# Starting the first layer's source-row gathers in the setup block, with a semaphore of their own for the source indices

A Trainium2 kernel in raw Bass, reviewed for correctness before it was run.

## The reference

~~~python
import numpy as np
import jax
import jax.numpy as jnp
def _softmax(x, axis=-1):
    return jax.nn.softmax(x, axis=axis)
def _gelu(x):
    return jax.nn.gelu(x, approximate=True)
def _silu(x):
    return jax.nn.silu(x)
def _sigmoid(x):
    return jax.nn.sigmoid(x)
def _layernorm(x, axis=-1, eps=1e-05):
    m = jnp.mean(x, axis=axis, keepdims=True)
    v = jnp.var(x, axis=axis, keepdims=True)
    return (x - m) / jnp.sqrt(v + eps)
def _scatter_add(tgt, idx, src, axis=0):
    return tgt.at[idx].add(src)
def _segment_sum(src, seg, n):
    return jax.ops.segment_sum(src, seg, n)
kernel_name = 'mk_gnn_resnorm_d4_gnn_r8_901455'
def setup_inputs(seed: int=0):
    np.random.seed(seed)
    _w = jnp.asarray
    def _rec_inputs():
        import jax
        import jax.numpy as jnp
        _gk = jax.random.key(seed)
        x = -0.000202 + 1 * jax.random.normal(jax.random.fold_in(_gk, 1), (6250, 128), jnp.float32)
        _s = jax.random.randint(jax.random.fold_in(_gk, 2), (100000,), 0, 6250, jnp.int32)
        _d = jax.random.randint(jax.random.fold_in(_gk, 3), (100000,), 0, 6250, jnp.int32)
        _loop = jnp.arange(6250, dtype=jnp.int32)
        src = jnp.concatenate([_s, _d, _loop])
        dst = jnp.concatenate([_d, _s, _loop])
        _o = jnp.argsort(dst, stable=True)
        src = src[_o]
        dst = dst[_o]
        edge_attr_128 = 2.93046e-05 + 1.00006 * jax.random.normal(jax.random.fold_in(_gk, 12), (206250, 128), jnp.float32)
        return (x, src, dst, edge_attr_128)
    x, src, dst, edge_attr_128 = _rec_inputs()
    def _L0_gnn_setup():
        import jax, jax.numpy as jnp
        import numpy as np
        N = 6250
        E = 100000
        IN_DIM = 128
        OUT_DIM = 128
        key = jax.random.key(seed)
        k1, k2, k3, k4, k5, k6 = jax.random.split(key, 6)
        x = jax.random.normal(k1, (N, IN_DIM), dtype=jnp.float32)
        edge_index = jax.random.randint(k2, (2, E), 0, N, dtype=jnp.int64)
        bound = 1.0 / np.sqrt(IN_DIM)
        w_self = jax.random.uniform(k3, (OUT_DIM, IN_DIM), minval=-bound, maxval=bound, dtype=jnp.float32)
        b_self = jax.random.uniform(k4, (OUT_DIM,), minval=-bound, maxval=bound, dtype=jnp.float32)
        w_neigh = jax.random.uniform(k5, (OUT_DIM, IN_DIM), minval=-bound, maxval=bound, dtype=jnp.float32)
        b_neigh = jax.random.uniform(k6, (OUT_DIM,), minval=-bound, maxval=bound, dtype=jnp.float32)
        return {'x': x, 'edge_index': edge_index, 'w_self': w_self, 'b_self': b_self, 'w_neigh': w_neigh, 'b_neigh': b_neigh}
    _L0_gnn_all = _L0_gnn_setup()
    _L0_gnn_in = {k: v for k, v in _L0_gnn_all.items() if k in ('w_self', 'b_self', 'w_neigh', 'b_neigh')}
    del _L0_gnn_all
    def _L1_gnn_setup():
        import jax, jax.numpy as jnp
        import numpy as np
        N_NODES = 6250
        N_EDGES = 80000
        N_F = 128
        E_F = 128
        U_F = 64
        HIDDEN = 256
        N_GRAPHS = 64
        def scatter_mean(src, index, dim_size):
            summed = jax.ops.segment_sum(src, index, num_segments=dim_size)
            counts = jax.ops.segment_sum(jnp.ones((src.shape[0],), dtype=src.dtype), index, num_segments=dim_size)
            return summed / jnp.maximum(counts, 1.0)[:, None]
        key = jax.random.key(seed)
        ks = jax.random.split(key, 12)
        s = 0.02
        x = jax.random.normal(ks[0], (N_NODES, N_F), dtype=jnp.float32)
        edge_index = jax.random.randint(ks[1], (2, N_EDGES), 0, N_NODES, dtype=jnp.int64)
        edge_attr = jax.random.normal(ks[2], (N_EDGES, E_F), dtype=jnp.float32)
        u = jax.random.normal(ks[3], (N_GRAPHS, U_F), dtype=jnp.float32)
        batch = jnp.sort(jax.random.randint(ks[4], (N_NODES,), 0, N_GRAPHS, dtype=jnp.int64))
        W1 = jax.random.normal(ks[5], (N_F + E_F, HIDDEN), dtype=jnp.float32) * s
        b1 = jnp.zeros((HIDDEN,), dtype=jnp.float32)
        W2 = jax.random.normal(ks[6], (HIDDEN, HIDDEN), dtype=jnp.float32) * s
        b2 = jnp.zeros((HIDDEN,), dtype=jnp.float32)
        W3 = jax.random.normal(ks[7], (N_F + HIDDEN + U_F, HIDDEN), dtype=jnp.float32) * s
        b3 = jnp.zeros((HIDDEN,), dtype=jnp.float32)
        W4 = jax.random.normal(ks[8], (HIDDEN, N_F), dtype=jnp.float32) * s
        b4 = jnp.zeros((N_F,), dtype=jnp.float32)
        return {'x': x, 'edge_index': edge_index, 'edge_attr': edge_attr, 'u': u, 'batch': batch, 'W1': W1, 'b1': b1, 'W2': W2, 'b2': b2, 'W3': W3, 'b3': b3, 'W4': W4, 'b4': b4}
    _L1_gnn_all = _L1_gnn_setup()
    _L1_gnn_in = {k: v for k, v in _L1_gnn_all.items() if k in ('u', 'W1', 'b1', 'W2', 'b2', 'W3', 'b3', 'W4', 'b4')}
    del _L1_gnn_all
    def _L2_gnn_setup():
        import jax, jax.numpy as jnp
        import numpy as np
        N, E = (1250, 80000)
        IN_DIM, EDGE_DIM, OUT_DIM = (128, 128, 128)
        key = jax.random.key(seed)
        ks = jax.random.split(key, 9)
        s = 0.02
        return {'x': jax.random.normal(ks[0], (N, IN_DIM), dtype=jnp.float32), 'edge_index': jax.random.randint(ks[1], (2, E), 0, N, dtype=jnp.int64), 'edge_attr': jax.random.normal(ks[2], (E, EDGE_DIM), dtype=jnp.float32), 'We': jax.random.normal(ks[3], (EDGE_DIM, IN_DIM), dtype=jnp.float32) * s, 'be': jnp.zeros((IN_DIM,), dtype=jnp.float32), 'W1': jax.random.normal(ks[4], (2 * IN_DIM, OUT_DIM), dtype=jnp.float32) * s, 'b1': jnp.zeros((OUT_DIM,), dtype=jnp.float32), 'W2': jax.random.normal(ks[5], (OUT_DIM, OUT_DIM), dtype=jnp.float32) * s, 'b2': jnp.zeros((OUT_DIM,), dtype=jnp.float32)}
    _L2_gnn_all = _L2_gnn_setup()
    _L2_gnn_in = {k: v for k, v in _L2_gnn_all.items() if k in ('We', 'be', 'W1', 'b1', 'W2', 'b2')}
    del _L2_gnn_all
    def _L3_gnn_setup():
        import jax, jax.numpy as jnp
        import numpy as np
        N_NODES = 12500
        N_EDGES = 200000
        IN_DIM = 128
        OUT_DIM = 32
        HEADS = 4
        NEG_SLOPE = 0.2
        EPS = 1e-16
        def _gat_layer(x, edge_index, W, att_src, att_dst, bias, gamma, beta):
            N = x.shape[0]
            H, C = (att_src.shape[1], att_src.shape[2])
            loop = jnp.arange(N, dtype=edge_index.dtype)
            src = jnp.concatenate([edge_index[0], loop])
            dst = jnp.concatenate([edge_index[1], loop])
            h = (x @ W).reshape(N, H, C)
            a_src = jnp.sum(h * att_src, axis=-1)
            a_dst = jnp.sum(h * att_dst, axis=-1)
            logits = a_src[src] + a_dst[dst]
            logits = jnp.where(logits > 0, logits, NEG_SLOPE * logits)
            seg_max = jax.ops.segment_max(logits, dst, num_segments=N)
            e = jnp.exp(logits - seg_max[dst])
            denom = jax.ops.segment_sum(e, dst, num_segments=N)
            alpha = e / (denom[dst] + EPS)
            msgs = h[src] * alpha[:, :, None]
            out = jax.ops.segment_sum(msgs, dst, num_segments=N)
            out = out.reshape(N, H * C) + bias
            mu = jnp.mean(out, axis=-1, keepdims=True)
            var = jnp.var(out, axis=-1, keepdims=True)
            out = (out - mu) * jax.lax.rsqrt(var + 1e-05) * gamma + beta
            return jax.nn.relu(out)
        key = jax.random.key(seed)
        ks = jax.random.split(key, 8)
        x = jax.random.normal(ks[0], (N_NODES, IN_DIM), dtype=jnp.float32)
        edge_index = jax.random.randint(ks[1], (2, N_EDGES), 0, N_NODES, dtype=jnp.int64)
        glorot = 1.0 / np.sqrt(IN_DIM)
        W = jax.random.uniform(ks[2], (IN_DIM, HEADS * OUT_DIM), dtype=jnp.float32, minval=-glorot, maxval=glorot)
        ga = 1.0 / np.sqrt(OUT_DIM)
        att_src = jax.random.uniform(ks[3], (1, HEADS, OUT_DIM), dtype=jnp.float32, minval=-ga, maxval=ga)
        att_dst = jax.random.uniform(ks[4], (1, HEADS, OUT_DIM), dtype=jnp.float32, minval=-ga, maxval=ga)
        bias = jnp.zeros((HEADS * OUT_DIM,), dtype=jnp.float32)
        gamma = jnp.ones((HEADS * OUT_DIM,), dtype=jnp.float32)
        beta = jnp.zeros((HEADS * OUT_DIM,), dtype=jnp.float32)
        return {'x': x, 'edge_index': edge_index, 'W': W, 'att_src': att_src, 'att_dst': att_dst, 'bias': bias, 'gamma': gamma, 'beta': beta}
    _L3_gnn_all = _L3_gnn_setup()
    _L3_gnn_in = {k: v for k, v in _L3_gnn_all.items() if k in ('W', 'att_src', 'att_dst', 'bias', 'gamma', 'beta')}
    del _L3_gnn_all
    return {'x': x, 'src': src, 'dst': dst, 'edge_attr_128': edge_attr_128, 'L0_gnn_w_self': _L0_gnn_in['w_self'], 'L0_gnn_b_self': _L0_gnn_in['b_self'], 'L0_gnn_w_neigh': _L0_gnn_in['w_neigh'], 'L0_gnn_b_neigh': _L0_gnn_in['b_neigh'], 'L1_gnn_u': _L1_gnn_in['u'], 'L1_gnn_W1': _L1_gnn_in['W1'], 'L1_gnn_b1': _L1_gnn_in['b1'], 'L1_gnn_W2': _L1_gnn_in['W2'], 'L1_gnn_b2': _L1_gnn_in['b2'], 'L1_gnn_W3': _L1_gnn_in['W3'], 'L1_gnn_b3': _L1_gnn_in['b3'], 'L1_gnn_W4': _L1_gnn_in['W4'], 'L1_gnn_b4': _L1_gnn_in['b4'], 'L2_gnn_We': _L2_gnn_in['We'], 'L2_gnn_be': _L2_gnn_in['be'], 'L2_gnn_W1': _L2_gnn_in['W1'], 'L2_gnn_b1': _L2_gnn_in['b1'], 'L2_gnn_W2': _L2_gnn_in['W2'], 'L2_gnn_b2': _L2_gnn_in['b2'], 'L3_gnn_W': _L3_gnn_in['W'], 'L3_gnn_att_src': _L3_gnn_in['att_src'], 'L3_gnn_att_dst': _L3_gnn_in['att_dst'], 'L3_gnn_bias': _L3_gnn_in['bias'], 'L3_gnn_gamma': _L3_gnn_in['gamma'], 'L3_gnn_beta': _L3_gnn_in['beta']}
def reference(x, src, dst, edge_attr_128, L0_gnn_w_self, L0_gnn_b_self, L0_gnn_w_neigh, L0_gnn_b_neigh, L1_gnn_u, L1_gnn_W1, L1_gnn_b1, L1_gnn_W2, L1_gnn_b2, L1_gnn_W3, L1_gnn_b3, L1_gnn_W4, L1_gnn_b4, L2_gnn_We, L2_gnn_be, L2_gnn_W1, L2_gnn_b1, L2_gnn_W2, L2_gnn_b2, L3_gnn_W, L3_gnn_att_src, L3_gnn_att_dst, L3_gnn_bias, L3_gnn_gamma, L3_gnn_beta):
    import jax
    import jax.numpy as jnp
    def _L0_gnn_ref(x, edge_index, w_self, b_self, w_neigh, b_neigh):
        import jax, jax.numpy as jnp
        import numpy as np
        N = 6250
        E = 100000
        IN_DIM = 128
        OUT_DIM = 128
        src = edge_index[0]
        dst = edge_index[1]
        n = x.shape[0]
        agg = jax.ops.segment_sum(x[src], dst, num_segments=n)
        deg = jax.ops.segment_sum(jnp.ones((src.shape[0],), dtype=x.dtype), dst, num_segments=n)
        deg = jnp.maximum(deg, 1.0)[:, None]
        mean_neigh = agg / deg
        return x @ w_self.T + b_self + mean_neigh @ w_neigh.T + b_neigh
    def _L1_gnn_ref(x, edge_index, edge_attr, u, batch, W1, b1, W2, b2, W3, b3, W4, b4):
        import jax, jax.numpy as jnp
        import numpy as np
        N_NODES = 6250
        N_EDGES = 80000
        N_F = 128
        E_F = 128
        U_F = 64
        HIDDEN = 256
        N_GRAPHS = 64
        def scatter_mean(src, index, dim_size):
            summed = jax.ops.segment_sum(src, index, num_segments=dim_size)
            counts = jax.ops.segment_sum(jnp.ones((src.shape[0],), dtype=src.dtype), index, num_segments=dim_size)
            return summed / jnp.maximum(counts, 1.0)[:, None]
        row, col = (edge_index[0], edge_index[1])
        h = jnp.concatenate([x[row], edge_attr], axis=1)
        h = jax.nn.relu(h @ W1 + b1) @ W2 + b2
        agg = scatter_mean(h, col, dim_size=x.shape[0])
        z = jnp.concatenate([x, agg, u[batch]], axis=1)
        return jax.nn.relu(z @ W3 + b3) @ W4 + b4
    def _L2_gnn_ref(x, edge_index, edge_attr, We, be, W1, b1, W2, b2):
        import jax, jax.numpy as jnp
        import numpy as np
        N, E = (1250, 80000)
        IN_DIM, EDGE_DIM, OUT_DIM = (128, 128, 128)
        src, dst = (edge_index[0], edge_index[1])
        num_nodes = x.shape[0]
        edge_emb = edge_attr @ We + be
        edge_agg = jax.ops.segment_sum(edge_emb, dst, num_segments=num_nodes)
        x_comb = jnp.concatenate([x, edge_agg], axis=-1)
        neigh = jax.ops.segment_sum(x_comb[src], dst, num_segments=num_nodes)
        h = x_comb + neigh
        return jax.nn.relu(h @ W1 + b1) @ W2 + b2
    def _L3_gnn_ref(x, edge_index, W, att_src, att_dst, bias, gamma, beta):
        import jax, jax.numpy as jnp
        import numpy as np
        N_NODES = 12500
        N_EDGES = 200000
        IN_DIM = 128
        OUT_DIM = 32
        HEADS = 4
        NEG_SLOPE = 0.2
        EPS = 1e-16
        def _gat_layer(x, edge_index, W, att_src, att_dst, bias, gamma, beta):
            N = x.shape[0]
            H, C = (att_src.shape[1], att_src.shape[2])
            loop = jnp.arange(N, dtype=edge_index.dtype)
            src = jnp.concatenate([edge_index[0], loop])
            dst = jnp.concatenate([edge_index[1], loop])
            h = (x @ W).reshape(N, H, C)
            a_src = jnp.sum(h * att_src, axis=-1)
            a_dst = jnp.sum(h * att_dst, axis=-1)
            logits = a_src[src] + a_dst[dst]
            logits = jnp.where(logits > 0, logits, NEG_SLOPE * logits)
            seg_max = jax.ops.segment_max(logits, dst, num_segments=N)
            e = jnp.exp(logits - seg_max[dst])
            denom = jax.ops.segment_sum(e, dst, num_segments=N)
            alpha = e / (denom[dst] + EPS)
            msgs = h[src] * alpha[:, :, None]
            out = jax.ops.segment_sum(msgs, dst, num_segments=N)
            out = out.reshape(N, H * C) + bias
            mu = jnp.mean(out, axis=-1, keepdims=True)
            var = jnp.var(out, axis=-1, keepdims=True)
            out = (out - mu) * jax.lax.rsqrt(var + 1e-05) * gamma + beta
            return jax.nn.relu(out)
        return _gat_layer(x, edge_index, W, att_src, att_dst, bias, gamma, beta)
    edge_index = jnp.stack([src, dst])
    batch0 = jnp.zeros((6250,), jnp.int32)
    x = _layernorm(x + _L0_gnn_ref(x, edge_index, L0_gnn_w_self, L0_gnn_b_self, L0_gnn_w_neigh, L0_gnn_b_neigh), axis=-1)
    x = _layernorm(x + _L1_gnn_ref(x, edge_index, edge_attr_128, L1_gnn_u, batch0, L1_gnn_W1, L1_gnn_b1, L1_gnn_W2, L1_gnn_b2, L1_gnn_W3, L1_gnn_b3, L1_gnn_W4, L1_gnn_b4), axis=-1)
    x = _layernorm(x + _L2_gnn_ref(x, edge_index, edge_attr_128, L2_gnn_We, L2_gnn_be, L2_gnn_W1, L2_gnn_b1, L2_gnn_W2, L2_gnn_b2), axis=-1)
    x = _layernorm(x + _L3_gnn_ref(x, edge_index, L3_gnn_W, L3_gnn_att_src, L3_gnn_att_dst, L3_gnn_bias, L3_gnn_gamma, L3_gnn_beta), axis=-1)
    return x
_drawn_inputs = setup_inputs
def setup_inputs(seed=0):
    import zlib
    import numpy as np
    out = dict(_drawn_inputs(seed))
    spreads = {'L1_gnn_b1': (0.0, 0.8),
     'L1_gnn_b2': (0.0, 0.8),
     'L1_gnn_b3': (0.0, 0.8),
     'L1_gnn_b4': (0.0, 0.282),
     'L2_gnn_be': (0.0, 0.1),
     'L2_gnn_b1': (0.0, 2.0),
     'L2_gnn_b2': (0.0, 0.372),
     'L3_gnn_bias': (0.0, 0.1),
     'L3_gnn_gamma': (1.0, 0.2),
     'L3_gnn_beta': (0.0, 0.1)}
    factors = {'L0_gnn_b_self': 3.745,
     'L0_gnn_w_neigh': 2.902,
     'L0_gnn_b_neigh': 2.984,
     'L1_gnn_u': 3.344,
     'L1_gnn_W1': 8.0,
     'L1_gnn_W2': 8.0,
     'L1_gnn_W3': 3.277,
     'L3_gnn_att_src': 32.04,
     'L3_gnn_att_dst': 64.0}
    for name, (base, spread) in spreads.items():
        noise = np.random.default_rng([zlib.crc32(name.encode()), seed]).standard_normal(out[name].shape)
        drawn = base * np.exp(spread * noise) if base else spread * noise
        out[name] = jnp.asarray(drawn.astype(out[name].dtype))
    for name, factor in factors.items():
        out[name] = (out[name] * factor).astype(out[name].dtype)
    return out
~~~

## The kernel before

This version passed the check below.

Parts that the change does not touch are left out, as marked.

~~~python
from contextlib import ExitStack
import numpy as np
import concourse.bass as bass
from concourse import mybir
F32 = mybir.dt.float32
I32 = mybir.dt.int32
FR = mybir.dt.float32r
BF = mybir.dt.bfloat16
ALU = mybir.AluOpType
ACT = mybir.ActivationFunctionType
AX = mybir.AxisListType
P = 128
G = 4
BIG = 3.0e38
HROW = 132
HB = 136
def plan(n_nodes, n_edges, n_rand):
    nb = -(-n_nodes // P)
    nt = -(-n_edges // (P * G)) * G
    lo, hi = [], []
    for b in range(nb):
        ends = []
        for d, sign in ((b * P, -1), (min((b + 1) * P, n_nodes), 1)):
            q = d / n_nodes
            mean = d + n_rand * q
            ends.append(mean + sign * (5 * (n_rand * q * (1 - q)) ** 0.5 + 2))
        lo.append(max(0, int(ends[0] // P)))
        hi.append(min(nt, int(-(-ends[1] // P))))
    lo[0], hi[-1] = 0, nt
    first = [min(b for b in range(nb) if lo[b] <= t < hi[b]) for t in range(nt)]
    last = [max(b for b in range(nb) if lo[b] <= t < hi[b]) for t in range(nt)]
    return nb, nt, lo, hi, first, last
class Queues:
    def __init__(self, sems):
# ... lines 35 to 37 left out
        self.seen = {}
    def put(self, eng, make, waits, sem=None, by=1):
        need = []
        for w in waits:
# ... lines 42 to 44 left out
            if self.seen.get((eng, id(s)), 0) < v:
                self.seen[(eng, id(s))] = v
                need.append((s, v))
        sem = sem if sem is not None else self.own[eng]
        self.count[id(sem)] = self.count.get(id(sem), 0) + by
        self.list[eng].append((need, make, sem, by))
        return sem, self.count[id(sem)]
    def emit(self, name, eng):
        for need, make, sem, by in self.list[name]:
            for s, v in need:
                eng.wait_ge(s, v)
            make(eng).then_inc(sem, by)
        self.list[name] = []
    def block(self, nc):
# ... lines 59 to 64 left out
class Chain:
    def __init__(self, nc, sem, own, idle):
        self.nc, self.sem, self.own, self.idle = nc, sem, own, idle
        self.at, self.gone, self.dry = 0, 0, False
        self.eng = {"tensor": nc.tensor, "vector": nc.vector, "scalar": nc.scalar, "gpsimd": nc.gpsimd,
                    "sync": nc.sync}
    def put(self, eng, make, waits, sem=None, by=1):
        e = self.eng[eng]
        if not self.dry:
            e.wait_ge(self.sem, self.at)
        if eng == "gpsimd":
            self.gone = self.gone + 16
            if not self.dry:
                e.sem_inc(self.idle, 1)
                make(e).then_inc(self.own, 16)
                e.wait_ge(self.own, self.gone)
                e.sem_inc(self.sem, 16)
        elif not self.dry:
            make(e).then_inc(self.sem, 16)
        self.at = self.at + 16
    def loop(self, n, body):
# ... lines 86 to 98 left out
def build(nc, n_nodes, n_edges, n_rand, a, out):
    NB, NT, LO, HI, FIRST, LAST = plan(n_nodes, n_edges, n_rand)
    NG = NT // G
    NBP = NB * P
    NRING = 26
    NR0, NR1, NR2 = NRING * HROW // 257, 8, 26
    NEA, NOH, NOHR = 4, 8, 8
    assert max(LAST[t] - FIRST[t] for t in range(NT)) <= 1
    ctx = ExitStack()
    with ctx:
        def sb(name, shape, dt=F32, c=ctx):
            return c.enter_context(nc.sbuf_tensor(name, shape, dt))
        def sem(name):
            return ctx.enter_context(nc.semaphore(name))
        ptab = nc.dram_tensor("ptab", [NBP, 256], F32)
        ytab = nc.dram_tensor("ytab", [NBP, 128], F32)
        htab = nc.dram_tensor("htab", [NBP, HROW], F32)
        rtab = nc.dram_tensor("rtab", [NT * P], F32)
        xg = nc.dram_tensor("xg", [NBP, 128], F32)
        hg = nc.dram_tensor("hg", [NBP, HB], F32)
        ng = nc.dram_tensor("ng", [NBP, 4], F32)
        og = nc.dram_tensor("og", [NBP, 128], F32)
        ring = sb("ring", [P, NRING * G * HROW])
        src = sb("src", [P, NT], I32)
        drel = sb("drel", [P, NT])
        dend = sb("dend", [P, NT])
        xs = sb("xs", [P, NB, P])
        hs = sb("hs", [P, NB, HB])
        nd = sb("nd", [P, NB, 4])
        am = sb("am", [P, NB, 8])
        iota = sb("iota", [P, 256])
        npcol = sb("npcol", [P, NB])
        oh = sb("oh", [P, NOH, 256])
        ident = sb("ident", [P, P])
        ones = sb("ones", [1, P])
        onec = sb("onec", [P, 1])
        epsc = sb("epsc", [P, 1])
        wA = sb("wA", [P, 2, P])
        w1e = sb("w1e", [P, 256])
        w1x = sb("w1x", [P, 256])
        w3 = sb("w3", [P, 3, 256])
        w23 = sb("w23", [P, 2, 256])
        w4 = sb("w4", [P, 2, P])
        l2w1 = sb("l2w1", [P, 2, P])
        l2w2 = sb("l2w2", [P, P])
        wew = sb("wew", [P, P])
        w3l = sb("w3l", [P, HB])
        rows = sb("rows", [1, 1024])
        cols = sb("cols", [P, 16])
        b2w3 = sb("b2w3", [1, 256])
        bew = sb("bew", [P, P])
        l3b = sb("l3b", [P, 3, P])
        tS = sb("tS", [P, 3, P])
        mS = sb("mS", [P, 256])
        hT = sb("hT", [P, 2, P])
        r = sb("r", [P, P])
        xT = sb("xT", [P, P])
        pO = sb("pO", [P, 256])
        indr = sb("indr", [1, P])
        st = sb("st", [P, 6])
        mv = sb("mv", [P, 2])
        sd = sb("sd", [P, 2])
        small = sb("small", [P, 64])
        flag = sb("flag", [P, 8])
        flagi = sb("flagi", [1, 1], I32)
        gidx = sb("gidx", [P, 2], I32)
        bank = [ctx.enter_context(nc.psum_tensor(f"bank{i}", [P, 512], F32)) for i in range(8)]
        A = bank[0:2]
        BT, BO = bank[6], bank[7]
        own = {k: sem(f"s_{k}") for k in ("tensor", "vector", "scalar", "gpsimd", "sync")}
        s_ring = [sem(f"s_ring{i}") for i in range(NRING)]
        s_ea = [sem(f"s_ea{i}") for i in range(NEA)]
        s_rst = [sem(f"s_rst{i}") for i in range(4)]
        s_dst = [sem(f"s_dst{i}") for i in range(3)]
        s_w, s_x, s_idx, s_tab, s_rt, s_out = (sem(f"s_{n}") for n in ("w", "x", "idx", "tab", "rt", "out"))
        s_tick, s_own, s_idle = sem("s_tick"), sem("s_own"), sem("s_idle")
        fast = Queues(own)
        to = [fast]
        def pe(make, *waits):
            return to[0].put("tensor", make, waits)
        def dve(make, *waits):
            return to[0].put("vector", make, waits)
        def act(make, *waits):
            return to[0].put("scalar", make, waits)
        def pool(make, *waits):
            return to[0].put("gpsimd", make, waits)
        def load(o, i, s, *waits):
            return to[0].put("sync", lambda e: e.dma_start(o, i), waits, s, 16)
        def gather(o, table, idx, s, *waits):
            return to[0].put("gpsimd", lambda e: e.indirect_dma_start(
                o, None, table, bass.IndirectOffsetOnAxis(ap=idx, axis=0)), waits, s, 16)
        def mm(o, lhsT, rhs, start, stop, *waits):
            return pe(lambda e: e.matmul(o, lhsT, rhs, start=start, stop=stop), *waits)
        def tr(o, i, *waits):
            n = i.shape[0]
            return pe(lambda e: e.transpose(o, i, ident[0:n, 0:n]), *waits)
        def copy(o, i, *waits):
            return act(lambda e: e.activation(o, i, ACT.Copy), *waits)
        def func(o, i, f, bias, scale, *waits):
            return act(lambda e: e.activation(o, i, f, bias=bias, scale=scale), *waits)
        def tt(o, x, y, op, *waits):
            return dve(lambda e: e.tensor_tensor(o, x, y, op), *waits)
        def ts(o, x, s1, s2, op0, op1, *waits):
            if s2 is None:
                return dve(lambda e: e.tensor_scalar(o, x, s1, None, op0), *waits)
            return dve(lambda e: e.tensor_scalar(o, x, s1, s2, op0, op1), *waits)
        def stt(o, x, s, y, op0, op1, *waits):
            return dve(lambda e: e.scalar_tensor_tensor(out=o, in0=x, scalar=s, in1=y, op0=op0, op1=op1), *waits)
        def reduce(o, x, op, *waits):
            return dve(lambda e: e.tensor_reduce(o, x, AX.X, op), *waits)
        pre = ExitStack()
        w2 = sb("w2", [P, 2, 256], c=pre)
        w3c = sb("w3c", [64, 256], c=pre)
        u0 = sb("u0", [64, 1], c=pre)
        l2e = sb("l2e", [P, P], c=pre)
        attb = sb("attb", [P, 2, P], c=pre)
        twid = sb("twid", [P, NT], I32, c=pre)
        tmp = sb("tmp", [P, NT], c=pre)
        c_id = pool(lambda e: e.memset(ident[:, :], 0.0))
        c_id = pool(lambda e: e.affine_select(out=ident[:, :], in_=ident[:, :], compare_op=ALU.not_equal, fill=1.0,
                                              base=0, pattern=[[-1, P]], channel_multiplier=1), c_id)
        c_on = pool(lambda e: e.memset(ones[:, :], 1.0))
        c_oc = pool(lambda e: e.memset(onec[:, :], 1.0))
        pool(lambda e: e.memset(epsc[:, :], 1e-5))
        pool(lambda e: e.iota(iota[:, :], pattern=[[1, 256]], base=0, channel_multiplier=0,
                              allow_small_or_imprecise_dtypes=True))
        pool(lambda e: e.iota(npcol[:, :], pattern=[[-P, NB]], base=0, channel_multiplier=-1,
                              allow_small_or_imprecise_dtypes=True))
        ring0 = ring[:, 0:NR0 * G * 257].rearrange("p (n f) -> p n f", f=257)
        pool(lambda e: e.memset(ring0[:, :, 128:129], 1.0))
        hflat = hs[:, :, :].rearrange("p a b -> p (a b)")
        xflat = xs[:, :, :].rearrange("p a b -> p (a b)")
        d_cur, d_nxt, d_off = (hflat[:, i * NT:(i + 1) * NT].bitcast(I32) for i in range(3))
        l_cur, l_prv = (xflat[:, i * NT:(i + 1) * NT].bitcast(I32) for i in range(2))
        l_rst = xflat[:, 2 * NT:3 * NT]
        load(src[:, :], a["srcT"], s_idx)
        load(d_cur, a["dstT"], s_idx)
        load(d_nxt, a["nxtT"], s_idx)
        load(d_off, a["tbase"].partition_broadcast(P), s_idx)
        load(twid[:, :], a["twide"].partition_broadcast(P), s_idx)
        load(l_cur, a["dst1"][1:1 + NT * P].rearrange("(p t) -> p t", p=P), s_idx)
        t_idx = load(l_prv, a["dst1"][0:NT * P].rearrange("(p t) -> p t", p=P), s_idx)
        for o, i in [
            (wA[:, 0, :], a["L0_selfT"]), (wA[:, 1, :], a["L0_neighT"]),
            (w1x[:, :], a["L1_W1"][0:128, :]), (w1e[:, :], a["L1_W1"][128:256, :]),
            (w2[:, :, :], a["L1_W2T"].rearrange("(c p) n -> p c n", p=P)),
            (w3[:, :, :], a["L1_W3"][0:384, :].rearrange("(c p) n -> p c n", p=P)),
            (w3c[:, :], a["L1_W3"][384:448, :]),
            (w4[:, :, :], a["L1_W4"].rearrange("(c p) n -> p c n", p=P)),
            (u0[:, :], a["L1_u"][0, :].rearrange("(p o) -> p o", o=1)),
            (l2e[:, :], a["L2_WeT"]),
            (l2w1[:, :, :], a["L2_W1"].rearrange("(c p) n -> p c n", p=P)),
            (l2w2[:, :], a["L2_W2"]),
            (w3l[:, 0:128], a["L3_W"]),
            (attb[:, 0, :], a["L3_att_src"].partition_broadcast(P)),
            (attb[:, 1, :], a["L3_att_dst"].partition_broadcast(P)),
            (rows[0:1, 0:128], a["L0_b_self"]), (rows[0:1, 128:256], a["L0_b_neigh"]),
            (rows[0:1, 256:512], a["L1_b1"]), (rows[0:1, 512:640], a["L1_b4"]),
            (rows[0:1, 640:768], a["L2_b2"]), (rows[0:1, 768:1024], a["L1_b3"]),
            (cols[:, 0:2], a["L1_b2c"]),
            (cols[:, 2:3], a["L2_be"].rearrange("(p o) -> p o", o=1)),
            (cols[:, 3:4], a["L2_b1"].rearrange("(p o) -> p o", o=1)),
            (l3b[:, 0, :], a["L3_bias"].partition_broadcast(P)),
            (l3b[:, 1, :], a["L3_gamma"].partition_broadcast(P)),
            (l3b[:, 2, :], a["L3_beta"].partition_broadcast(P)),
        ]:
            t_w = load(o, i.rearrange("(o n) -> o n", o=1) if len(i.shape) == 1 else i, s_w)
        v = tt(drel[:, :], d_cur, d_off, ALU.subtract, t_idx)
        v1 = reduce(flag[:, 0:1], drel[:, :], ALU.min, v)
        v2 = tt(tmp[:, :], drel[:, :], twid[:, :], ALU.subtract, v)
        v2 = reduce(flag[:, 1:2], tmp[:, :], ALU.max, v2)
        v3 = tt(tmp[:, :], l_prv, l_cur, ALU.subtract, v2)
        v3 = reduce(flag[:, 2:3], tmp[:, :], ALU.max, v3)
        v1 = ts(flag[:, 0:1], flag[:, 0:1], 0.0, None, ALU.is_lt, None, v1)
        v2 = ts(flag[:, 1:2], flag[:, 1:2], 0.0, None, ALU.is_ge, None, v2)
        v3 = ts(flag[:, 2:3], flag[:, 2:3], 0.0, None, ALU.is_gt, None, v3)
        v4 = tt(tmp[:, 0:NT - 1], d_cur[:, 1:NT], d_cur[:, 0:NT - 1], ALU.subtract, v3)
        v4 = reduce(flag[:, 3:4], tmp[:, 0:NT - 1], ALU.min, v4)
        v4 = ts(flag[:, 3:4], flag[:, 3:4], 0.0, None, ALU.is_le, None, v4)
        v = reduce(flag[:, 4:5], flag[:, 0:4], ALU.add, v1, v2, v3, v4)
        c = mm(bank[0][0:1, 0:1], flag[:, 4:5], onec[:, :], True, True, v, c_oc)
        dve(lambda e: e.tensor_copy(flagi[:, :], bank[0][0:1, 0:1]), c)
        tt(dend[:, :], d_nxt, d_cur, ALU.not_equal)
        v = tt(l_rst, l_prv, l_cur, ALU.not_equal)
        v = ts(l_rst, l_rst, -BIG, None, ALU.mult, None, v)
        t_rt = load(rtab[:].rearrange("(p t) -> p t", p=P), l_rst, s_rt, v)
        t_x = load(xs[:, :, :], a["x_pad"].rearrange("(b p) f -> p b f", p=P), s_x, t_rt)
        for m in range(2):
            for k in range(2):
                c = mm(BT[:, m * 256:(m + 1) * 256], w2[:, k, m * P:(m + 1) * P], w3[:, 1 + k, :], k == 0, k == 1,
                       t_w, c_id)
        copy(w23[:, :, :], BT[:, :].rearrange("p (c n) -> p c n", c=2), c)
        for k in range(2):
            c = mm(BO[0:1, 0:256], cols[:, k:k + 1], w3[:, 1 + k, :], k == 0, k == 1)
        copy(b2w3[:, :], BO[0:1, 0:256], c)
        c = mm(bank[2][:, 0:128], l2e[:, :], l2w1[:, 1, :], True, True)
        copy(wew[:, :], bank[2][:, 0:128], c)
        c = mm(bank[3][:, 0:128], cols[:, 2:3].broadcast_to([P, P]), l2w1[:, 1, :], True, True)
        copy(bew[:, :], bank[3][:, 0:128], c)
        for m in range(2):
            mm(bank[4][:, m:m + 1], w3c[:, m * P:(m + 1) * P], u0[:, :], True, False)
            c = mm(bank[4][:, m:m + 1], rows[0:1, 768 + m * P:768 + (m + 1) * P], ones[0:1, 0:1], False, True, c_on)
        copy(cols[:, 4:6], bank[4][:, 0:2], c)
        for s in range(2):
            v = tt(attb[:, s, :], attb[:, s, :], w3l[:, 0:128], ALU.mult, t_w)
            reduce(w3l[:, 128 + 4 * s:132 + 4 * s], attb[:, s, :].rearrange("p (h c) -> p h c", h=4), ALU.add, v)
        pre.close()
        fast.block(nc)
        strays = nc.values_load(flagi[0:1, 0:1], min_val=0, max_val=4 * P)
        def norm(o, x, *waits, pause=1):
            v = dve(lambda e: e.bn_stats(out=st[:, :], in_=x), *waits)
            yield
            v = dve(lambda e: e.bn_aggr(out=mv[:, :], in_=st[:, :]), v)
            yield
            v = act(lambda e: e.activation(sd[:, 0:1], mv[:, 1:2], ACT.Sqrt, bias=epsc[:, 0:1]), v)
            for _ in range(pause):
                yield
            v = dve(lambda e: e.reciprocal(sd[:, 1:2], sd[:, 0:1]), v)
# ... lines 317 to 319 left out
        def post0(n, t_acc):
            e0, deg, ind, rinv, pen = end["post"], n.nd[:, 0:1], n.nd[:, 1:2], n.nd[:, 2:3], n.nd[:, 3:4]
            v = dve(lambda e: e.tensor_copy(deg, n.acc[:, 128:129]), t_acc)
            v1 = ts(rinv, deg, 1.0, None, ALU.max, None, v)
            ts(ind, deg, 1.0, None, ALU.min, None, v)
            ts(pen, deg, 0.0, -BIG, ALU.is_equal, ALU.mult, v)
            v1 = dve(lambda e: e.reciprocal(rinv, rinv), v1)
# ... lines 327 to 329 left out
            yield
            tr(BT[:, 0:128], n.x, t_x, e0)
            tr(BT[:, 128:256], mS[:, 0:128], v3)
            t1 = tr(BT[:, 256:384], mS[:, 128:256], c1)
# ... lines 334 to 474 left out
        def expected():
# ... lines 476 to 485 left out
            def env(b):
                k = min(P, n_nodes - b * P)
                def done(tok):
                    acc_free[b % 2] = tok
                return Nodes(acc=A[b % 2], x=xs[:, b, :], h=hs[:, b, :], nd=nd[:, b, :], am=am[:, b, :], done=done,
                           rows=lambda t: t[b * P:(b + 1) * P, :], out=(out[b * P:b * P + k, :], k))
            oh_at = {}
            def onehots(buf, n, gi, key, places=iota, where=drel, js=range(G)):
                free = oh_at.setdefault(key, [0, [None] * n])[1]
                got = []
                for t in (gi * G + j for j in js):
                    w = (LAST[t] - FIRST[t] + 1) * P
                    s = oh_at[key][0] % n
                    oh_at[key][0] += 1
                    got.append((s, ts(buf[:, s, 0:w], places[:, 0:w], where[:, t:t + 1], None, ALU.is_equal, None, free[s])))
                return got
            def segsum(gi, got, buf, key, rhs, w, post, *waits, js=range(G)):
                for j in js:
                    t = gi * G + j
                    s, t_oh = got[j]
                    for c, b in enumerate(range(FIRST[t], LAST[t] + 1)):
                        first, last = t == LO[b], t == HI[b] - 1
                        parts = rhs(j)
                        for i, x in enumerate(parts):
                            tok = mm(A[b % 2][:, 0:w], buf[:, s, c * P:(c + 1) * P], x, first and i == 0,
                                     last and i == len(parts) - 1, t_oh, acc_free[b % 2] if first else None, *waits)
                        if last:
                            posts.append(post(env(b), tok))
                    oh_at[key][1][s] = tok
                    if post in (post0, post2):
                        advance()
                return tok
            def view(n, w):
                return ring[:, 0:n * G * w].rearrange("p (n g f) -> p n g f", n=n, g=G)
            def steps(stages, n):
                lags = [lag for lag, _ in stages]
                for i in range(min(lags), n + max(lags)):
                    for lag, f in stages:
                        if 0 <= i - lag < n and (i >= 0 or lag < 0):
                            f(i - lag)
                finish()
            ring_free = [None] * NRING
            ea_free = [None] * NEA
            g_tok, e_tok, o_tok = {}, {}, {}
            def fetch(gi, rv, n, table, w, ready):
                for j in range(G):
                    t = gi * G + j
                    g_tok[gi] = gather(rv[:, gi % n, j, 0:w], table, src[:, t:t + 1], s_ring[gi % n],
                                       ring_free[gi % n], *ready)
            rv0 = view(NR0, 257)
            def fetch0(gi):
                fetch(gi, rv0, NR0, a["x"], 128, [])
                e_tok[gi] = load(rv0[:, gi % NR0, :, 129:257], a["ea_r"][gi].rearrange("p (g f) -> p g f", g=G),
                                 s_ea[gi % NEA], ring_free[gi % NR0], ea_free[gi % NEA])
            def onehot0(gi):
                o_tok[gi] = onehots(oh, NOH, gi, "oh")
            def sum0(gi):
                ring_free[gi % NR0] = ea_free[gi % NEA] = segsum(
                    gi, o_tok[gi], oh, "oh", lambda j: [rv0[:, gi % NR0, j, :]], 257, post0, g_tok[gi], e_tok[gi])
            v = stt(dend[:, :], drel[:, :], 1.0, dend[:, :], ALU.add, ALU.mult)
            t_dend = ts(dend[:, :], dend[:, :], -1.0, None, ALU.add, None, v)
            steps([(0, onehot0), (1, sum0), (-3, fetch0)], NG)
            l1 = ExitStack()
            ea = sb("ea", [P, NEA, G, P], c=l1)
            ohr = sb("ohr", [P, NOHR, 256], FR, c=l1)
            hi = sb("hi", [P, 3, G * 256], FR, c=l1)
            lo = sb("lo", [P, 3, G * 256], FR, c=l1)
            rv1 = view(NR1, 256)
            ready1 = [end["tab"], end["post"], end["q"]]
            m_free, m_tok, h_tok, lo_tok, h_free = [None] * 4, {}, {}, {}, [None] * 3
            def fetch1(gi):
                fetch(gi, rv1, NR1, ptab[:, :], 256, ready1)
                e_tok[gi] = load(ea[:, gi % NEA, :, :], a["ea_t"][gi].rearrange("p (g f) -> p g f", g=G),
                                 s_ea[gi % NEA], ea_free[gi % NEA], *ready1)
            def mlp(gi, h):
                k = 2 * (gi % 2) + h
                for j in range(2):
                    tok = mm(bank[2 + k][:, j * 256:(j + 1) * 256], ea[:, gi % NEA, 2 * h + j, :], w1e[:, :],
                             True, True, e_tok[gi], m_free[k])
                m_tok[gi, h] = ea_free[gi % NEA] = tok
            def add(gi, h):
                k = 2 * (gi % 2) + h
                g = rv1[:, gi % NR1, 2 * h:2 * h + 2, :].rearrange("p g f -> p (g f)")
                m_free[k] = tt(g, bank[2 + k][:, :], g, ALU.add, m_tok[gi, h], g_tok[gi])
            def high(gi):
                g = rv1[:, gi % NR1, :, :].rearrange("p g f -> p (g f)")
                h_tok[gi] = func(hi[:, gi % 3, :], g, ACT.Relu, 0.0, 1.0, m_free[2 * (gi % 2) + 1], h_free[gi % 3])
            def low(gi):
                g = rv1[:, gi % NR1, :, :].rearrange("p g f -> p (g f)")
                lo_tok[gi] = stt(lo[:, gi % 3, :], g, 0.0, hi[:, gi % 3, :].bitcast(F32), ALU.max, ALU.subtract,
                                 h_tok[gi], h_free[gi % 3])
                ring_free[gi % NR1] = lo_tok[gi]
            def place(gi, js):
                o_tok[gi] = o_tok.get(gi, []) + onehots(ohr, NOHR, gi, "ohr", js=js)
            def sum1(gi, js):
                def parts(j):
                    return [x[:, gi % 3, j * 256:(j + 1) * 256] for x in (hi, lo)]
                h_free[gi % 3] = segsum(gi, o_tok[gi], ohr, "ohr", parts, 256, post1, lo_tok[gi], js=js)
            def at(f, gi, *more):
                if gi is not None and 0 <= gi < NG:
                    return f(gi, *more)
            ring_free[:] = [None] * NRING
            o_tok.clear()
            for i in range(-3, NG + 2):
                at(fetch1, i + 3)
                for h in range(2):
# ... lines 592 to 606 left out
            def fetch2(gi):
                fetch(gi, rv2, NR2, ytab[:, :], 128, ready2)
            def sum2(gi):
                ring_free[gi % NR2] = segsum(gi, o_tok[gi], oh, "oh", lambda j: [rv2[:, gi % NR2, j, :]], 128, post2,
                                             g_tok[gi])
            steps([(0, onehot0), (1, sum2), (1 - NR2, fetch2)], NG)
            l3 = ExitStack()
            rst = sb("rst", [G * 4, 4, P], c=l3)
# ... lines 615 to 630 left out
            M, RT, FB, ZB = bank[2:4], bank[4:6], bank[6], bank[7]
# ... lines 632 to 639 left out
            def fetch3(gi):
                fetch(gi, rv3, NRING, htab[:, :], HROW, ready3)
            def resets(gi):
                for j in range(G):
                    e = (gi * G + j) * P
                    r_tok[gi] = load(rst[4 * j:4 * j + 4, gi % 4, :], rtab[e:e + P].partition_broadcast(4),
                                     s_rst[gi % 4], s_tok.get(gi - 4), t_rt, *ready3)
            def pack(gi):
                k_tok[gi] = copy(pk[:, gi % 3, :].rearrange("p (g h) -> p g h", g=G), rv3[:, gi % NRING, :, 128:132],
                                 g_tok[gi], t_tok.get(gi - 3))
            def turn(gi):
                t_tok[gi] = tr(RT[gi % 2][0:16, 0:P], pk[:, gi % 3, :], k_tok[gi], s_tok.get(gi - 2))
# ... lines 652 to 662 left out
            def most(gi):
                for j in range(G):
                    t = gi * G + j
                    s, t_oh = a_tok[gi][j]
                    for c, b in enumerate(range(FIRST[t], LAST[t] + 1)):
                        first, last, o = t == LO[b], t == HI[b] - 1, 0 if t % 2 else 13
                        tok = mm(M[b % 2][:, 0:26], ohA[:, s, c * P:(c + 1) * P], fend[:, gi % 3, j, o:o + 26], first, last,
                                 t_oh, f_tok[gi], m_free.get(b - 2) if first else None)
                        if last:
                            whole.append((b, tok))
# ... lines 673 to 710 left out
            def logits(gi):
# ... lines 712 to 714 left out
                w = rv3[:, gi % NRING, :, 128:132]
                v = tt(z, zb[:, :, 0:4], w, ALU.add, y_tok[gi], g_tok[gi])
                yield
                v = stt(l, z, 0.2, z, ALU.mult, ALU.max, v, e3_tok.get(gi - 2))
# ... lines 719 to 725 left out
            def sum3(gi):
                ring_free[gi % NRING] = segsum(gi, o_tok[gi], oh, "oh", lambda j: [rv3[:, gi % NRING, j, :]], HROW, post3,
                                               v_tok[gi])
                if gi + NRING < NG:
                    fetch3(gi + NRING)
            for gi in range(min(NRING, NG)):
                fetch3(gi)
            def fill(ga, gb):
                at(scan, ga + 2)
                yield
                at(weigh, gb)
                yield
                if 0 <= ga < NG:
                    a_tok[ga] = []
                    for j in range(G):
                        a_tok[ga] += onehots(ohA, 8, ga, "ohA", places, dend, [j])
                        yield
                if gb is not None and 0 <= gb < NG:
                    o_tok[gb] = []
                    for j in range(G):
                        o_tok[gb] += onehots(oh, NOH, gb, "oh", js=[j])
                        yield
            def aside():
                for _ in range(8):
                    if posts:
                        advance()
                        yield
            def in_turn(chains):
                while chains:
                    for c in list(chains):
                        if next(c, 0) is not None:
                            chains.remove(c)
            ia, ib = -2, -2
            while ib < NG + 4:
                for n in range(2 if NG - 8 <= ia < NG + 4 else 1):
                    ga, k = ia if n == 0 else NG + 9, ib - 1
                    go = not (0 <= k < NG and LAST[k * G + G - 1] not in am_tok)
                    gb = [ib - lag if go else None for lag in range(5)]
                    at(resets, ga + 2)
                    at(dests, ib + 2 if go else None)
                    at(most, ga - 4)
                    at(turn, ga)
                    at(pack, ga + 1)
                    at(by_node, gb[0])
                    at(sum3, gb[4])
                    chains = [at(ends, ga - 3), at(logits, gb[2]), fill(ga - 3, gb[3]), aside(), tops()]
                    in_turn([c for c in chains if c is not None])
                    at(back, ga - 2)
                    at(spread, gb[1])
                    ib += go
                ia += 1
            finish()
            l3.close()
            fast.block(nc)
            nc.sync.wait_ge(*end["out"])
            nc.sync.wait_ge(s_tab, fast.count[id(s_tab)])
            nc.sync.wait_ge(s_rt, fast.count[id(s_rt)])
        def any_order():
            for s, v in (t_x, t_rt):
                nc.sync.wait_ge(s, v)
            nc.sync.sem_inc(s_tick, 16)
            ch = to[0] = Chain(nc, s_tick, s_own, s_idle)
            ch.at = 16
            end.update(post=None, tab=None, out=None, q=None)
            row, acc = ring[:, 0:257], ring[:, 512:769]
            iob, ohg, oTg, away = (ring[:, 1024 + i * P:1024 + (i + 1) * P] for i in range(4))
            v4, mg, df, pcb = ring[:, 1536:2048], ring[:, 2048:2052], ring[:, 2052:2053], ring[:, 2053:2054]
            z4, l4 = ring[:, 2056:2060], ring[:, 2060:2064]
            big = ring[:, 2064:2064 + 512]
            dbi = big[:, 0:128].bitcast(I32)
            eat = big[:, 128:256]
            pcol0 = ring[:, 2600:2601]
            n = Nodes(acc=acc, x=xs[:, 0, :], h=hs[:, 0, :], nd=nd[:, 0, :], am=am[:, 0, :], done=lambda tok: None)
            lay = {}
            def at_block(b, tab):
                return tab[bass.ds(b * P, P), :]
            def tile_idx(g, j):
                e = (g * G + j) * P
                load(gidx[:, 0:1], a["src1"][bass.ds(e, P)].rearrange("(p o) -> p o", o=1), None)
                load(gidx[:, 1:2], a["dst1"][bass.ds(e + 1, P)].rearrange("(p o) -> p o", o=1), None)
                dve(lambda e: e.tensor_copy(df, gidx[:, 1:2]))
                ts(ohg, iob, df, None, ALU.is_equal, None)
                return e
            def add_rows(w):
                mm(bank[0][:, 0:w], ohg, row[:, 0:w], True, True)
                tt(acc[:, 0:w], acc[:, 0:w], bank[0][:, 0:w], ALU.add)
            def over_blocks(tiles, post, x_in, x_out, first=False, last=False):
                dve(lambda e: e.tensor_copy(iob, iota[:, 0:128]))
                ts(pcb, npcol[:, 0:1], -1.0, None, ALU.mult, None)
                def block(b):
                    n.rows = lambda t: at_block(b, t)
                    n.out = at_block(b, og), P
                    load(n.x, at_block(b, x_in), None)
                    if first:
                        dve(lambda e: e.memset(n.h, 0.0))
                    else:
                        load(n.h, at_block(b, hg), None)
                        load(n.nd, at_block(b, ng), None)
                    dve(lambda e: e.memset(acc, 0.0))
                    tiles()
                    for _ in post(n, None):
                        pass
                    if not last:
                        load(at_block(b, x_out), n.x, None)
                        load(at_block(b, hg), n.h, None)
                        load(at_block(b, ng), n.nd, None)
                    ts(iob, iob, float(P), None, ALU.add, None)
                    ts(pcb, pcb, float(P), None, ALU.add, None)
                ch.loop(NB, block)
            def each_tile(f):
                def group(g):
                    for j in range(G):
                        f(g, j)
                return lambda: ch.loop(NG, group)
            def part_of(arr, g, j):
                return arr[bass.ds(g, 1), :, j * P:(j + 1) * P].rearrange("o p f -> (o p) f")
            def tile0(g, j):
                tile_idx(g, j)
                load(row[:, 129:257], part_of(a["ea_r"], g, j), None)
                gather(row[:, 0:128], a["x"], gidx[:, 0:1], None)
                add_rows(257)
            def tile1(g, j):
                tile_idx(g, j)
                load(eat, part_of(a["ea_t"], g, j), None)
                gather(row[:, 0:256], ptab[:, :], gidx[:, 0:1], None)
                mm(bank[2][:, 0:256], eat, w1e[:, :], True, True)
                tt(row[:, 0:256], row[:, 0:256], bank[2][:, 0:256], ALU.add)
                ts(row[:, 0:256], row[:, 0:256], 0.0, None, ALU.max, None)
                add_rows(256)
            def tile2(g, j):
                tile_idx(g, j)
                gather(row[:, 0:128], ytab[:, :], gidx[:, 0:1], None)
                add_rows(128)
            def tile3(g, j):
                e = tile_idx(g, j)
                load(dbi, a["dst1"][bass.ds(e + 1, P)].partition_broadcast(P), None)
                gather(row[:, 0:HROW], htab[:, :], gidx[:, 0:1], None)
            def tile3_max(g, j):
                tile3(g, j)
# ... lines 865 to 871 left out
            def tile3_sum(g, j):
# ... lines 873 to 877 left out
                tt(l4, l4, bank[2][:, 4:8], ALU.subtract)
                ts(l4, l4, 0.0, None, ALU.min, None)
                func(row[:, 128:132], l4, ACT.Exp, 0.0, 1.0)
                tt(heads(row[:, 0:128]), heads(row[:, 0:128]), row[:, 128:132].unsqueeze(2).broadcast_to([P, 4, 32]),
# ... lines 882 to 894 left out
            load(out, og[0:n_nodes, :], None)
            nc.sync.wait_ge(s_tick, ch.at)
            to[0] = fast
        with nc.If(strays == 0):
# ... lines 899 to 901 left out
def lay_out(inputs, n_nodes, n_edges, n_rand):
# ... lines 903 to 908 left out
    out["x_pad"] = x
    src = np.zeros(ep, np.int32)
    src[:n_edges] = i["src"]
    out["srcT"] = np.ascontiguousarray(src.reshape(nt, P).T)
    dst = np.full(ep + 2, npad - 1, np.int32)
    dst[0] = -1
# ... lines 915 to 921 left out
    out["twide"] = np.array([P * (c - b + 1) for b, c in zip(first, last)], np.int32)
    out["src1"] = src
    ea = np.zeros((ep, 128), np.float32)
    ea[:n_edges] = i["edge_attr_128"]
# ... lines 926 to 932 left out
    for name in ("L0_gnn_b_self", "L0_gnn_b_neigh", "L1_gnn_u", "L1_gnn_W1", "L1_gnn_b1", "L1_gnn_W3",
# ... lines 934 to 936 left out
        v = np.ascontiguousarray(i[name])
        out[name.replace("_gnn", "")] = v.reshape(128) if "att" in name else v
    return out
def kernel(**inputs):
# ... lines 941 to 945 left out
    aps = {k: nc.dram_tensor(k, v.shape, mybir.dt.from_np(v.dtype), kind="ExternalInput").ap()
           for k, v in arrays.items()}
    out = nc.dram_tensor("out", (n_nodes, 128), F32, kind="ExternalOutput").ap()
# ... lines 949 to 952 left out
~~~

## The change

The first layer's source-row gathers for up to nine groups of edge tiles are issued in the setup block, as soon as the source index table has arrived. They then overlap the index checks and the weight folding. The index table gets its own semaphore `s_src`, so the gathers do not wait for the other index loads. The ordered path takes over the finished tokens in `fetch0`, and the any-order path waits for the same gathers before it reuses the ring.

~~~diff
--- before.py
+++ after.py
@@ -170,9 +170,9 @@
         s_ea = [sem(f"s_ea{i}") for i in range(NEA)]
         s_rst = [sem(f"s_rst{i}") for i in range(4)]
         s_dst = [sem(f"s_dst{i}") for i in range(3)]
         s_w, s_x, s_idx, s_tab, s_rt, s_out = (sem(f"s_{n}") for n in ("w", "x", "idx", "tab", "rt", "out"))
-        s_tick, s_own, s_idle = sem("s_tick"), sem("s_own"), sem("s_idle")
+        s_tick, s_own, s_idle, s_src = sem("s_tick"), sem("s_own"), sem("s_idle"), sem("s_src")
         fast = Queues(own)
         to = [fast]
         def pe(make, *waits):
             return to[0].put("tensor", make, waits)
@@ -230,9 +230,9 @@
         xflat = xs[:, :, :].rearrange("p a b -> p (a b)")
         d_cur, d_nxt, d_off = (hflat[:, i * NT:(i + 1) * NT].bitcast(I32) for i in range(3))
         l_cur, l_prv = (xflat[:, i * NT:(i + 1) * NT].bitcast(I32) for i in range(2))
         l_rst = xflat[:, 2 * NT:3 * NT]
-        load(src[:, :], a["srcT"], s_idx)
+        t_src = load(src[:, :], a["srcT"], s_src)
         load(d_cur, a["dstT"], s_idx)
         load(d_nxt, a["nxtT"], s_idx)
         load(d_off, a["tbase"].partition_broadcast(P), s_idx)
         load(twid[:, :], a["twide"].partition_broadcast(P), s_idx)
@@ -262,8 +262,13 @@
             (l3b[:, 1, :], a["L3_gamma"].partition_broadcast(P)),
             (l3b[:, 2, :], a["L3_beta"].partition_broadcast(P)),
         ]:
             t_w = load(o, i.rearrange("(o n) -> o n", o=1) if len(i.shape) == 1 else i, s_w)
+        early = {}
+        for gi in range(min(9, NR0, NG)):
+            for j in range(G):
+                t = gi * G + j
+                early[gi] = gather(ring0[:, t, 0:128], a["x"], src[:, t:t + 1], s_ring[gi], t_src)
         v = tt(drel[:, :], d_cur, d_off, ALU.subtract, t_idx)
         v1 = reduce(flag[:, 0:1], drel[:, :], ALU.min, v)
         v2 = tt(tmp[:, :], drel[:, :], twid[:, :], ALU.subtract, v)
         v2 = reduce(flag[:, 1:2], tmp[:, :], ALU.max, v2)
@@ -533,9 +538,12 @@
                     g_tok[gi] = gather(rv[:, gi % n, j, 0:w], table, src[:, t:t + 1], s_ring[gi % n],
                                        ring_free[gi % n], *ready)
             rv0 = view(NR0, 257)
             def fetch0(gi):
-                fetch(gi, rv0, NR0, a["x"], 128, [])
+                if gi in early:
+                    g_tok[gi] = early[gi]
+                else:
+                    fetch(gi, rv0, NR0, a["x"], 128, [])
                 e_tok[gi] = load(rv0[:, gi % NR0, :, 129:257], a["ea_r"][gi].rearrange("p (g f) -> p g f", g=G),
                                  s_ea[gi % NEA], ring_free[gi % NR0], ea_free[gi % NEA])
             def onehot0(gi):
                 o_tok[gi] = onehots(oh, NOH, gi, "oh")
@@ -780,9 +788,9 @@
             nc.sync.wait_ge(*end["out"])
             nc.sync.wait_ge(s_tab, fast.count[id(s_tab)])
             nc.sync.wait_ge(s_rt, fast.count[id(s_rt)])
         def any_order():
-            for s, v in (t_x, t_rt):
+            for s, v in (t_x, t_rt, *early.values()):
                 nc.sync.wait_ge(s, v)
             nc.sync.sem_inc(s_tick, 16)
             ch = to[0] = Chain(nc, s_tick, s_own, s_idle)
             ch.at = 16
~~~

## The check

The check is the build for the chip, then a run in the instruction-level simulator with its race detector on. The run must end, and the outputs must be finite and agree with the reference within bounds. The ways it can end:

A. it passes
B. a data race: two accesses to the same memory (SBUF, PSUM or DRAM) that nothing orders, a PSUM bank conflict among them
C. a semaphore race: a wait that different increments can meet, or an increment or clear that is not ordered with a wait and can change what the wait sees
D. deadlock or hang: instructions wait on each other for ever, whether the build finds the cycle, the simulator stops, or the run times out
E. NaN or inf turns up in an output or on the way
F. wrong values: finite, but they differ from the reference by more than the check allows
G. a read of memory that was never written or still holds another tile's data, or an access out of bounds
H. the build refuses the kernel: no space, an operand or instruction that the hardware rules do not allow, or a check of the builder such as low-precision accumulation
I. the chip stops the program with an error

## The review, before the run

**Sizes.** 206250 edges give `NT` = 1612 and `NG` = 403. `NR0` = 26·132 // 257 = 13. So `range(min(9, NR0, NG))` is nine groups, or 36 gathers, in slots 0 to 8 of 13.

**Addresses.** `ring0[:, t, 0:128]` starts at column 257·t with t = 4·gi + j. `rv0[:, gi, j, 0:128]` is (4·gi + j)·257 on the same base, so `sum0` reads where the early gathers wrote. The last early column is below 9252, inside the ring.

**Index table.** `src` is written by one load on `s_src`, so `t_src` is 16 and no other increment can meet it. The only reader shown is the gather, on gpsimd, which waits for `t_src` before the first of the 36. Later `fetch` calls carry no wait for `src`, but gpsimd has already waited in the setup block. Padding indices are zero, so all rows are in bounds.

**`s_idx`.** One load left this semaphore, so six remain and `t_idx` becomes 96. The value comes from `count`, not from a constant. The DVE wait on `t_idx` still covers `d_cur`, `d_nxt`, `d_off`, `twid`, `l_cur` and `l_prv`.

**Ring in the setup block.** The only other access is the Pool memset of `ring0[:, :, 128:129]`. It is not ordered by a semaphore against the early gathers, but it writes column 128 of each row and they write 0 to 127. The old code already ran interleaved accesses unordered: `fetch0` loads columns 129:257 of four rows while the gathers fill 0:128 of the same rows. Strided disjointness was therefore already relied on. The `pre` tensors are separate from `ring`, so `pre.close()` frees nothing that a gather touches.

**Ring semaphores.** Each early group adds 4·16 = 64 to `s_ring[gi]`, and `early[gi]` is the last token, value 64. All four must finish to reach it. This matches the Trainium skill's DMA page, where only the full increment means the data has landed. `sum0` waits for `g_tok[gi]` and `e_tok[gi]` as before. Slot 0 is next used by group 13, whose gather waits for `ring_free[0]`, the last matmul of `sum0(0)`. PE has passed the wait at 64 by then, so the rise to 128 cannot be confused with it. Groups 9 to 12 use untouched slots. The total per semaphore is unchanged, so later phases count the same.

**Deadlock.** In the Pool queue the memsets, iotas and `affine_select` come before the gathers, so `c_id`, `c_on` and `c_oc` do not depend on them. The `src` load is the first entry in sync's queue and waits for nothing. No cycle.

**Crossing the block and the branch.** The old code already let the `xs` load cross the end of `fast.block(nc)` and waited for `t_x` in `post0`. Counts carry over, since `post0` uses setup tokens after the block.

**Any-order path.** It puts `row`, `acc`, `iob` and the rest in ring columns 0 to 2600, most of them under the early gathers. `for s, v in (t_x, t_rt, *early.values())` makes sync wait for all nine groups before `sem_inc(s_tick, 16)`. Every `Chain.put` waits for `s_tick` at 16 or more, so no write to those buffers can pass a late gather. Column 128 keeps its 1.0.

**Python scope.** `gather` binds its arguments per call, so the loop variables are not captured late. The new outer `gi`, `j`, `t` are shadowed in the nested functions shown.

**Resources and numerics.** One semaphore more, about 52 in all here. 36 outstanding gathers is fewer than `steps` allows later, where `fetch2` runs 25 groups ahead. The same rows reach the same matmuls in the same order, so values do not change.

**Least trust.** The omitted body of `Queues.block` and the `nc.If`, crossed by tokens of Pool gathers for the first time. The visible use of setup tokens after the block makes a reset there unlikely.

Chances: A 93%, B 2%, C 1%, D 1%, E 0.5%, F 0.5%, G 0.5%, H 1%, I 0.5%.

Forecast: A

## The result

The version passed the check.

## Why

The move is safe because each place where the early gathers meet other work keeps an order or a set of disjoint bytes. No run with a part left out is shown, so the slips below are reasoning, each of them not run.

**Index table before the gathers.** `t_src = load(src[:, :], a["srcT"], s_src)` is the only increment of `s_src` up to 16, and the first gather on gpsimd waits for it. Had the load stayed on `s_idx`, seven loads would have shared one count. A wait for 16 could then be met by pieces of several loads, while part of `src` was still unwritten. The Trainium skill's page "DMA: Bandwidth & Descriptors" describes that kind of early completion on a shared semaphore.

**The other index loads.** Six loads remain on `s_idx`, so `t_idx` falls to 96. The number comes from the `self.count.get(id(sem), 0) + by` bookkeeping in `put`, so no constant was left stale. A literal 112 would have held DVE for ever.

**Same addresses on both sides.** The gather writes `ring0[:, t, 0:128]` with t = 4·gi + j, at column 257·t. `sum0` reads `rv0[:, gi % NR0, j, :]`, which for gi below 13 starts at the same column. Column 128 holds the 1.0 from the Pool memset. No semaphore orders the memset against the gathers, but the gathers stop at column 127.

**The count per group.** Each group adds 4·16 = 64 to `s_ring[gi]`, and `early[gi]` keeps the token of the last gather, value 64. `g_tok[gi] = early[gi]` hands it to `sum0`, and the `else` stops a second fetch. A second fetch on top would have written the same rows again, with no wait shown between the two sets of gathers.

**Slot reuse.** There are nine early groups and 13 slots, so no early gather meets a slot in use. Group 13 is the first to return to slot 0, and `ring_free[0]`, set by `sum0(0)`, orders it. Without the `NR0` bound and with a larger count, t would run past the 52 rows of `ring0`.

**The any-order path.** It keeps `row`, `acc`, `iob` and the rest in ring columns 0 to 2600, and the early gathers reach column 35·257 + 127 = 9122. The line `for s, v in (t_x, t_rt, *early.values()):` makes sync wait for all nine groups before `sem_inc(s_tick, 16)`, which every `Chain.put` needs.

**What is not settled.** The reference sorts the edges by `dst`, so the check's inputs most likely give `strays` 0 and take the ordered path. The pass then says nothing about the new wait in `any_order`, which rests on the code alone. The bodies of `Queues.block` and of the `nc.If` are left out, so that tokens stay valid across them follows from the visible use of `t_x` and from the pass. Whether the change saves time is not shown.

## On a chip

The Trainium skill's page "Debugging Trainium Hangs" lists too many descriptors for the SBUF carveout on the Pool queue as a cause of hangs, and nothing shown says whether the simulator models that limit for 36 gathers issued in the setup block. The code makes it no new kind of load, since the third loop already issues up to 26 groups of four gathers at once. No run on a chip is shown.

## The review in hindsight

The forecast was right. What decided it was taking the three places the early gathers could collide and closing each by number. The nine groups fit in 13 slots. The semaphore reaches exactly 64 per group before the next user of slot 0. The any-order buffers lie at columns 0 to 2600, under a wait on every early token.

Checking that `t_idx` follows from `count` was also needed, since taking one load off a shared semaphore can strand a fixed wait.

One gap is real but did not matter: the review checks the any-order path but does not say whether the check's inputs would take it. With edges sorted by `dst`, that path probably does not execute, so a race in it would probably not have moved the result. A note that the other branch probably goes unexercised was missing.

## What to carry to other kernels

When a transfer is moved ahead of a branch, list every path that later reuses its destination, and find the wait on each path, including the one the test inputs may not take. When a load is taken off a shared semaphore, recompute every wait on that semaphore and give the early consumer a semaphore that only its own load can raise. Count the early transfers against the slots, and check that the reader's view computes the same address as the early writer's view.
